# A change to a kernel

A Trainium2 kernel in raw Bass. Each change is traced through the code before it is run; then its result is given, and at the end why.

## The inputs

The reference program's inputs, by name, type and shape:

~~~text
x: float32 [16, 128, 128]
cond_1024: float32 [16, 128]
fside_BxSx3_0: float32 [16, 128, 3]
L0_cond_norm1_w: float32 [128]
L0_cond_qkv_w: float32 [384, 128]
L0_cond_q_norm_w: float32 [8]
L0_cond_k_norm_w: float32 [8]
L0_cond_proj_w: float32 [128, 128]
L0_cond_proj_b: float32 [128]
L0_cond_norm2_w: float32 [128]
L0_cond_w1: float32 [341, 128]
L0_cond_w3: float32 [341, 128]
L0_cond_w2: float32 [128, 341]
L0_cond_ada_w: float32 [768, 128]
L0_cond_ada_b: float32 [768]
L1_cond_norm_g: float32 [128]
L1_cond_norm_b: float32 [128]
L1_cond_Wq: float32 [128, 128]
L1_cond_bq: float32 [128]
L1_cond_Wk: float32 [128, 128]
L1_cond_bk: float32 [128]
L1_cond_Wv: float32 [128, 128]
L1_cond_bv: float32 [128]
L1_cond_emb_W: float32 [128, 256]
L1_cond_emb_b: float32 [256]
L1_cond_sn_g: float32 [128]
L1_cond_sn_b: float32 [128]
L1_cond_out_W: float32 [128, 128]
L1_cond_out_b: float32 [128]
~~~

## The kernel

This version passes the check below. Parts that the changes do not touch are left out, as marked.

~~~python
import math
import numpy as np
import concourse.bass as bass
from concourse import mybir
from concourse.alu_op_type import AluOpType as ALU
from contextlib import ExitStack
F32 = mybir.dt.float32
BF16 = mybir.dt.bfloat16
I32 = mybir.dt.int32
ACT = mybir.ActivationFunctionType
X_AXIS = mybir.AxisListType.X
B, T, D = 16, 128, 128
H = 16
DH = D // H
ROPE = DH // 6 * 6
AXES = ROPE // 2
FFN = int(2 * (4 * D) / 3)
FC = -(-FFN // 128)
# ... lines 19 to 28 left out
PAIRS = H // 2
VW = 32
EPS0, EPS1 = 1e-6, 1e-5
SCALE = DH ** -0.5
MAGIC = 0x5F3759DF
ROUND = 1.5 * 2.0 ** 23
TWO_PI_A = 6.28125
TWO_PI_B = float(np.float32(round((2 * math.pi - TWO_PI_A) * 2 ** 21) / 2 ** 21))
TWO_PI_C = 2 * math.pi - TWO_PI_A - TWO_PI_B
# ... lines 38 to 43 stand in the diff
    return not isinstance(b, int) or 0 <= b < B
def wait(eng, sem, value):
    if not isinstance(value, int) or value > 0:
        eng.wait_ge(sem, value)
def pipeline(eng, body, first, last, end, start):
    last = first + (last - first) // 2 * 2
# ... lines 50 to 56 left out
def steps(eng, body, next_body=None):
    pipeline(eng, body, 3, B - LEAD, B - 1, -LEAD)
    for t in (B - 1, B):
        if next_body is not None:
            next_body(t - B - 1, (t - B - 1) % 2)
        body(t, t % 2)
def at(t, k):
    return isinstance(t, int) and t == k
# ... lines 65 to 68 left out
def dit_then_linear_attention(nc, x, cond, pos, norm1_w, qkv_w, q_norm_w, k_norm_w, proj_w, proj_b,
                              norm2_w, w1, w3, w2, ada_w, ada_b, norm_g, norm_b, Wq, bq, Wk, bk, Wv,
                              bv, emb_W, emb_b, sn_g, sn_b, out_W, out_b, out):
    ctx = ExitStack()
    with ctx:
        def sb(name, shape, dt=F32):
            return ctx.enter_context(nc.sbuf_tensor(name, shape, dt))
        def sem(name):
            return ctx.enter_context(nc.semaphore(name))
        ident = sb("ident", [128, 128])
        identb = sb("identb", [128, 128], BF16)
        ones = sb("ones", [1, 128])
        blocks = sb("blocks", [128, 128])
# ... lines 82 to 88 stand in the diff
        qkv_n = sb("qkv_n", [128, 3, D])
        proj_n = sb("proj_n", [128, D])
        w1_n = sb("w1_n", [128, FC, D])
        w3_n = sb("w3_n", [128, FC, D])
        w2_n = sb("w2_n", [128, FC * 128])
        ada_n = sb("ada_n", [128, 6, D])
        emb_n = sb("emb_n", [128, 2 * D])
        lin_n = sb("lin_n", [128, 3, D])
        outw_n = sb("outw_n", [128, D])
        adaT = sb("adaT", [128, 6 * D])
        qkvT = sb("qkvT", [128, 3 * D])
        projT = sb("projT", [128, D])
        w1T = sb("w1T", [128, FC * 128])
        w3T = sb("w3T", [128, FC * 128])
        w2T = sb("w2T", [128, FC, D])
        lin = sb("lin", [128, 3, D])
        outw = sb("outw", [128, D])
        nbb = sb("nbb", [128, 128])
        bias_qv = sb("bias_qv", [128, 2 * D])
        bias_k = sb("bias_k", [128, 1])
        par = sb("par", [128, NROW])
        condT = sb("condT", [128, B])
        csilu = sb("csilu", [128, B])
        ctanh = sb("ctanh", [128, B])
        modr = sb("modr", [128, 6, B])
        embr = sb("embr", [128, 2, B])
        mods = sb("mods", [128, B, NMOD])
# ... lines 116 to 119 left out
        rope = sb("rope", [128, B, TBL])
        big = sb("big", [128, B, D])
        ms = sb("ms", [128, B])
        ry = sb("ry", [128, B])
        rt = sb("rt", [128, B])
        rstd_x = sb("rstd_x", [128, B])
# ... lines 126 to 139 left out
        kT = [sb(f"kT{p}", [128, PAIRS, 2, T], BF16) for p in range(2)]
        nmax = [sb(f"nmax{p}", [128, H]) for p in range(2)]
        mparts = sb("mparts", [128, 128], BF16)
# ... lines 143 to 145 left out
        vpad = [sb(f"vpad{p}", [128, H, VW]) for p in range(2)]
# ... lines 147 to 173 left out
        qs = two("qs", UNIT, H, DH)
        qe = two("qe", UNIT, H, DH)
        qsum = sb("qsum", [128, UNIT, H])
        qrec = two("qrec", UNIT, H)
        qx = two("qx", UNIT, H, DH)
# ... lines 179 to 183 left out
        hs = two("hs", UNIT * T)
        hg = two("hg", UNIT, T)
        res = sb("res", [128, B, D])
# ... lines 187 to 195 stand in the diff
        consts = sem("consts")
        padded = sem("padded")
        seeded = sem("seeded")
        stored = sem("stored")
        pt = sem("pt")
        pv_v = sem("pv_v")
        pv_a = sem("pv_a")
        pv_g = sem("pv_g")
# ... lines 204 to 287 left out
        d_rstd = sem("d_rstd")
        d_late = sem("d_late")
        d_th = sem("d_th")
# ... lines 291 to 303 stand in the diff
            def did(ins):
                nonlocal n
                n += 1
                ins.then_inc(sm, 1)
                v.wait_ge(sm, n)
            did(nc.vector.tensor_scalar(t_.bitcast(I32), s_.bitcast(I32), 1, None, ALU.logical_shift_right))
            did(nc.vector.tensor_scalar(y_.bitcast(I32), t_.bitcast(I32), -1.0, float(MAGIC), ALU.mult, ALU.add))
            for _ in range(3):
                did(nc.vector.tensor_tensor(t_, y_, y_, ALU.mult))
                did(nc.vector.scalar_tensor_tensor(t_, t_, -0.5, s_, ALU.mult, ALU.mult))
                did(nc.vector.scalar_tensor_tensor(y_, t_, 1.5, y_, ALU.add, ALU.mult))
            return n
# ... lines 316 to 321 left out
        def blocks_gpsimd(g):
            q = nc.gpsimd
            def normed(src, mean, rstd, centred, made, used):
                def step(t, p):
                    u, xs_ = t, xs2[p]
                    if not is_unit(u):
                        return
                    wait(g, used, u - 1)
                    x_ = src[:, pair(u), :]
                    if mean is not None:
                        q.tensor_tensor(xs_[:, :, :], x_, mean[:, pair(u)].unsqueeze(2).to_broadcast([128, UNIT, D]),
                                        ALU.subtract).then_inc(centred, 1)
                        g.wait_ge(centred, u + 1)
                        x_ = xs_[:, :, :]
                    q.tensor_tensor(xs_[:, :, :], x_, rstd[:, pair(u)].unsqueeze(2).to_broadcast([128, UNIT, D]),
                                    ALU.mult).then_inc(made, 1)
# ... lines 338 to 388 left out
            def c_step(t, p):
# ... lines 390 to 393 left out
                if is_unit(t + 1):
# ... lines 395 to 397 left out
                    q.tensor_tensor(qs[p1][:, :, :, :], qvb[p1][:, :, 0:D].rearrange("p u (h d) -> p u h d", d=DH),
                                    qmax[p1][:, :, :].unsqueeze(3).to_broadcast([128, UNIT, H, DH]), ALU.subtract).then_inc(c_qs, 1)
                if is_unit(t):
                    g.wait_ge(c_qrec, t + 1)
                    wait(g, c_qxTp, t - 1)
                    q.tensor_tensor(qx[p][:, :, :, :], qe[p][:, :, :, :],
                                    qrec[p][:, :, :].unsqueeze(3).to_broadcast([128, UNIT, H, DH]), ALU.mult).then_inc(c_qx, 1)
# ... lines 405 to 418 left out
        def blocks_scalar(a, start=None):
# ... lines 420 to 425 left out
            def b_step(t, p):
                def tanh(c):
                    u = t + 1
                    if is_unit(u):
                        a.wait_ge(b_gu, FC * u + c + 1)
                        wait(a, b_y, FC * (u - 1) + c + 1)
                        q.activation(th[c][:, :], bank[GU_BANK[c]][:, 0:UNIT * T], ACT.Tanh, scale=0.5).then_inc(b_th, 1)
                if is_unit(t + 2):
                    a.wait_ge(b_xsT, t + 3)
                    wait(a, b_gu, FC * (t + 1))
# ... lines 436 to 443 left out
            def c_step(t, p):
# ... lines 445 to 458 left out
                if is_unit(t):
                    a.wait_ge(c_qxTp, t + 1)
                    wait(a, c_yp, t - 1)
                    q.activation(flat(qxT[p]), bank[6][:, 0:UNIT * D], ACT.Copy).then_inc(c_qxT, 1)
# ... lines 463 to 503 left out
        def blocks_vector(v, start=None):
# ... lines 505 to 577 left out
            def c_step(t, p):
# ... lines 579 to 593 left out
                if is_unit(t + 2):
# ... lines 595 to 598 left out
                    q.tensor_tensor(qvb[p][:, :, :], bank[2 + p][:, :].rearrange("p (u f) -> p u f", f=2 * D),
                                    bias_qv[:, :].unsqueeze(1).to_broadcast([128, UNIT, 2 * D]), ALU.add).then_inc(c_qvb, 1)
                if is_unit(t + 1):
                    v.wait_ge(c_qe, t + 2)
                    q.tensor_reduce(qsum[:, :, :], qe[p1][:, :, :, :], X_AXIS, ALU.add).then_inc(c_qsum, 1)
                if is_unit(t + 2):
                    u = t + 2
                    v.wait_ge(c_qvb, u + 1)
                    q.tensor_reduce(qmax[p][:, :, :], qvb[p][:, :, 0:D].rearrange("p u (h d) -> p u h d", d=DH),
                                    X_AXIS, ALU.max).then_inc(c_qmax, 1)
                    v.wait_ge(c_k, u + 1)
                    q.tensor_reduce(kmax[:, :], bank[1][:, 0:UNIT * T].rearrange("p (u t) -> p u t", t=T),
                                    X_AXIS, ALU.max, negate=True).then_inc(c_km, 1)
# ... lines 612 to 619 left out
                if is_unit(t + 2):
# ... lines 621 to 623 left out
                    q.tensor_scalar(knb[p][:, :], kmax[:, :], bias_k[:, 0:1], bias_k[:, 0:1], ALU.subtract, ALU.add).then_inc(c_nb, 1)
# ... lines 625 to 641 left out
        def blocks_tensor(e, start=None):
# ... lines 643 to 647 left out
            def b_step(t, p):
                def hidden(c):
                    u = t + 1
                    if is_unit(u):
# ... lines 652 to 656 left out
                        wait(e, b_ff, FC * (u - 1) + c + 1)
# ... lines 658 to 660 left out
                def back(c):
                    if is_unit(t):
                        e.wait_ge(b_ff, FC * t + c + 1)
# ... lines 664 to 687 left out
            def c_step(t, p):
# ... lines 689 to 718 left out
                if is_unit(t + 2):
                    u = t + 2
                    wait(e, c_kx, u)
                    q.matmul(bank[1][:, 0:UNIT * T], lin[:, 2, :], flat(hT2[p]), start=True, stop=True).then_inc(c_k, 1)
# ... lines 723 to 731 left out
            def d_step(t, p):
# ... lines 733 to 737 left out
                if is_unit(t + 1):
# ... lines 739 to 741 left out
                    q.matmul(bank[2 + p1][:, 0:UNIT * T], outw[:, :], hs[p1][:, :], start=True, stop=True).then_inc(d_op, 1)
                if is_unit(t):
                    e.wait_ge(d_hg, t + 1)
                    wait(e, s_res, t - 1)
                    turned(bank[4 + p], lambda j: hg[p][:, j, :], d_hgT)
            e.wait_ge(c_y, U)
# ... lines 748 to 759 stand in the diff
                sp.dma_start(wn[0:LAST, FC - 1, :], w[(FC - 1) * 128:FFN, :]).then_inc(ld_rest, 16)
            sp.dma_start(w2_n[:, 0:FFN], w2).then_inc(ld_rest, 16)
            sp.dma_start(emb_n[:, :], emb_W).then_inc(ld_rest, 16)
            for i, w in enumerate((Wq, Wv, Wk)):
                sp.dma_start(lin_n[:, i, :], w).then_inc(ld_rest, 16)
            sp.dma_start(outw_n[:, :], out_W).then_inc(ld_rest, 16)
            sp.dma_start(bqv[:, 0:D], bq.rearrange("(a n) -> a n", a=1)).then_inc(ld_rest, 16)
            sp.dma_start(bqv[:, D:2 * D], bv.rearrange("(a n) -> a n", a=1)).then_inc(ld_rest, 16)
            with sp.Fori(0, NG) as g:
                sp.wait_ge(s_res, (g + 1) * (GRP // UNIT))
                sp.dma_start(out[bass.ds(g * GRP, GRP), :, :].rearrange("b t f -> t b f"),
                             res[:, bass.ds(g * GRP, GRP), :]).then_inc(stored, 16)
            sp.wait_ge(stored, 16 * NG)
# ... lines 773 to 805 stand in the diff
                    w_e = qkw[:, s:s + 1, e:ROPE:2].to_broadcast([128, B, AXES])
                    w_o = qkw[:, s:s + 1, 1 - e:ROPE:2].to_broadcast([128, B, AXES])
# ... lines 808 to 816 stand in the diff
                    return
                wait(g, s_parts, PARTS * (b - 2) + PARTS)
                g.wait_ge(s_qk, b + 1)
                f4 = rope[:, bass.ds(b, 1), :].rearrange("p a (u s d) -> p (a u) s d", u=2, s=2)
                qk4 = qk[p][:, :, :].rearrange("p (s h) d -> p s h d", s=2)
                rot4 = rot[p][:, :, :].rearrange("p (s h) d -> p s h d", s=2)
                pa4 = partner[:, :, :].rearrange("p (s h) d -> p s h d", s=2)
                q.tensor_tensor(rot4, qk4, f4[:, 0, :, :].unsqueeze(2).to_broadcast([128, 2, H, DH]), ALU.mult)
                for e in range(2):
                    last = q.tensor_tensor(pa4[:, :, :, e::2], qk4[:, :, :, 1 - e:ROPE:2],
                                           f4[:, 1, :, e:ROPE:2].unsqueeze(2).to_broadcast([128, 2, H, AXES]), ALU.mult)
                last.then_inc(s_rot, 1)
                g.wait_ge(s_rot, ROT * b + 1)
                q.tensor_tensor(rot[p][:, :, 0:ROPE], rot[p][:, :, 0:ROPE], partner[:, :, :], ALU.add).then_inc(s_rot, 1)
                g.wait_ge(s_ss, SEED * b + SEED)
                y_, s_, t_ = qv_y[p][:, :], qv_s[p][:, :], qv_t[:, :]
                for k in range(3):
                    q.tensor_tensor(t_, y_, y_, ALU.mult).then_inc(s_newton, 1)
                    g.wait_ge(s_newton, NEWT * b + 4 * k + 1)
                    q.tensor_tensor(t_, t_, s_, ALU.mult).then_inc(s_newton, 1)
                    g.wait_ge(s_newton, NEWT * b + 4 * k + 2)
                    q.tensor_tensor(t_, three_halves[:, :], t_, ALU.subtract).then_inc(s_newton, 1)
                    g.wait_ge(s_newton, NEWT * b + 4 * k + 3)
                    q.tensor_tensor(y_, y_, t_, ALU.mult).then_inc(s_newton, 1)
                    g.wait_ge(s_newton, NEWT * b + 4 * k + 4)
                g.wait_ge(s_rot, ROT * b + 2)
                q.tensor_tensor(rot[p][:, :, :], rot[p][:, :, :],
                                qv_y[p][:, :].unsqueeze(2).to_broadcast([128, 2 * H, DH]), ALU.mult).then_inc(s_rot, 1)
            g.wait_ge(pv_g, 13)
            steps(g, step)
            blocks_gpsimd(g)
# ... lines 848 to 880 stand in the diff
                    if is_seq(t):
                        a.wait_ge(s_e, NC * t + c + 1)
                        wait(a, s_o, NC * (t - 1) + c + 1)
                        q.activation(probs[c][:, :, :].rearrange("p h t -> p (h t)"), bank[E_BANK[c % 2]][:, :],
                                     ACT.Exp, scale=SCALE).then_inc(s_p, 1)
                def stacked(k):
# ... lines 887 to 890 left out
                    js = slice(PAIRS // 2, PAIRS)
                    if k == 0:
                        a.wait_ge(s_st, 2 * b + 2)
                        wait(a, s_e, NC * (b - 2) + NC)
                        q.activation(qT[q1][:, js, :], sb_[:, 0, :, :], ACT.Copy)
                    elif k == 1:
                        q.activation(kT[q1][0:64, js, 0, :], sb_[0:64, 1, :, :], ACT.Copy)
                    else:
                        q.activation(kT[q1][64:128, js, 1, :], sb_[64:128, 1, :, :], ACT.Copy).then_inc(s_st1, 1)
# ... lines 900 to 914 left out
                if is_seq(t + 4):
                    b = t + 4
                    q.activation(hT[q0][:, :], bank[W_BANK][:, 0:T], ACT.Identity,
                                 bias=mods[:, bass.ds(b, 1), S1:S1 + 1].rearrange("p a f -> p (a f)"),
                                 scale=mods[:, bass.ds(b, 1), A1:A1 + 1].rearrange("p a f -> p (a f)")).then_inc(s_hT, 1)
                if is_seq(t):
                    a.wait_ge(s_mTp, t + 1)
                    wait(a, s_e, NC * (t - 2) + NC)
                    q.activation(mT[q0][:, :], bank[E_BANK[0]][:, 0:T // 2].bitcast(BF16), ACT.Copy).then_inc(s_mT, 1)
                stacked(1)
                stacked(2)
                if is_seq(t + 4):
# ... lines 927 to 929 left out
                    q.activation(qk2[q0][:, :, :].rearrange("p h d -> p (h d)"), bank[W_BANK][:, 0:2 * D], ACT.Square).then_inc(s_sq, 1)
                if is_seq(t - 1):
# ... lines 932 to 934 left out
                    q.activation(oT[:, :], bank[P_BANK][:, 0:T], ACT.Copy).then_inc(s_oT, 1)
                exp(0)
                if is_seq(t + 4):
                    b = t + 4
                    wait(a, s_rot, ROT * (b - 2) + 1)
                    q.activation(qk[q0][:, :, :].rearrange("p h d -> p (h d)"), bank[W_BANK][:, 0:2 * D], ACT.Copy).then_inc(s_qk, 1)
# ... lines 941 to 945 left out
                if is_seq(t - 1):
                    b = t - 1
                    q.activation(pr[:, :], bank[P_BANK][:, 0:T], ACT.Identity,
                                 bias=mods[:, bass.ds(b, 1), GB1:GB1 + 1].rearrange("p a f -> p (a f)"),
                                 scale=mods[:, bass.ds(b, 1), G1:G1 + 1].rearrange("p a f -> p (a f)")).then_inc(s_pr, 1)
                if is_seq(t + 4):
                    b = t + 4
                    q.activation(vall[:, bass.ds(b, 1), :].rearrange("p a f -> p (a f)"), bank[W_BANK][:, 2 * D:3 * D],
                                 ACT.Copy).then_inc(s_vall, 1)
# ... lines 955 to 957 left out
                if is_seq(t):
                    b = t
# ... lines 960 to 966 stand in the diff
            q = nc.vector
            n = 0
            def did(ins):
                nonlocal n
                n += 1
                ins.then_inc(pv_v, 1)
# ... lines 973 to 984 stand in the diff
            did(q.tensor_scalar(turns[:, :], turns[:, :], -ROUND, None, ALU.add))
            did(q.scalar_tensor_tensor(r0, turns[:, :], -TWO_PI_A, posn[:, :], ALU.mult, ALU.add))
            did(q.scalar_tensor_tensor(r0, turns[:, :], -TWO_PI_B, r0, ALU.mult, ALU.add))
            did(q.scalar_tensor_tensor(r0, turns[:, :], -TWO_PI_C, r0, ALU.mult, ALU.add))
            did(q.scalar_tensor_tensor(r1, r0, -1.0, r0, ALU.mult, ALU.max))
# ... lines 990 to 1036 stand in the diff
                    if is_seq(t + 1):
                        b = t + 1
                        v.wait_ge(s_s, NC * b + c + 1)
                        if c == 0:
                            wait(v, s_mp, b - 1)
                        q.tensor_reduce(nmax[q1][:, c * HPC:(c + 1) * HPC],
                                        bank[S_BANK[c % 2]][:, :].rearrange("p (h t) -> p h t", t=T),
                                        X_AXIS, ALU.max, negate=True).then_inc(s_max, 1)
                def cut(k):
# ... lines 1046 to 1048 left out
                    both = parts[q0][:, :, :, :].rearrange("p s h (k d) -> p (s h) k d", d=DH)
                    pq = parts[q0][:, 0, :, :].rearrange("p h (k d) -> p h k d", d=DH)
                    pk = parts[q0][:, 1, :, :].rearrange("p h (k d) -> p h k d", d=DH)
# ... lines 1052 to 1063 left out
                def seed(k):
# ... lines 1065 to 1067 left out
                    if k == 0:
                        v.wait_ge(s_sq, b + 1)
                        wait(v, s_newton, NEWT * (b - 2) + NEWT)
                        q.tensor_reduce(qv_ms[q0][:, :], qk2[q0][:, :, :], X_AXIS, ALU.add).then_inc(s_ss, 1)
                    else:
                        v.wait_ge(s_ss, SEED * b + k)
                    if k == 1:
                        q.tensor_scalar(qv_s[q0][:, :], qv_ms[q0][:, :], 0.5 / DH, 0.5 * EPS0, ALU.mult, ALU.add).then_inc(s_ss, 1)
# ... lines 1076 to 1085 left out
                if is_seq(t - 1):
# ... lines 1087 to 1089 left out
                    q.reciprocal(rsum[:, :], oq[:, :, DH:DH + 1].rearrange("p h a -> p (h a)")).then_inc(s_rec, 1)
                if is_seq(t + 5):
                    b = t + 5
                    wait(v, s_xsT, b - 1)
                    q.tensor_scalar(xs[q1][:, :], xin[:, bass.ds(b, 1), :].rearrange("p a f -> p (a f)"),
                                    rstd_x[:, bass.ds(b, 1)], None, ALU.mult).then_inc(s_xs, 1)
                if is_seq(t - 1):
# ... lines 1097 to 1099 left out
                    q.tensor_tensor(o[:, :, :], bank[O_BANK][:, :].rearrange("p (h w) -> p h w", w=VW)[:, :, 0:DH],
                                    rsum[:, :].unsqueeze(2).to_broadcast([128, H, DH]), ALU.mult).then_inc(s_on, 1)
# ... lines 1102 to 1105 left out
                if is_seq(t + 2):
# ... lines 1107 to 1113 left out
                    q.tensor_copy(kT[q0][64:128, js, 1, :], sb_[64:128, 1, :, :]).then_inc(s_st0, 1)
# ... lines 1115 to 1120 left out
                if is_seq(t - 1):
                    b = t - 1
                    v.wait_ge(s_prT, b + 1)
                    q.tensor_tensor(x1[:, bass.ds(b, 1), :].rearrange("p a f -> p (a f)"), bank[P_BANK][:, 0:D],
                                    xin[:, bass.ds(b, 1), :].rearrange("p a f -> p (a f)"), ALU.add).then_inc(s_x1, 1)
# ... lines 1126 to 1133 left out
                if is_seq(t + 1):
# ... lines 1135 to 1137 left out
                    q.tensor_copy(mparts[:, 0:H], nmax[q1][:, :]).then_inc(s_mh, 1)
                    v.wait_ge(s_mh, b + 1)
                    q.tensor_tensor(mparts[:, H:2 * H], nmax[q1][:, :], mparts[:, 0:H], ALU.subtract).then_inc(s_mp, 1)
# ... lines 1141 to 1186 stand in the diff
                    if not is_seq(t):
                        return
                    if c == 0:
                        e.wait_ge(s_mT, t + 1)
                    wait(e, s_p, NC * t + c - 1)
                    for i in range(HPC):
                        h = c * HPC + i
                        dst = bank[E_BANK[c % 2]][:, i * T:(i + 1) * T]
                        q.matmul(dst, kT[q0][:, h // 2, h % 2, :], qT[q0][:, h // 2, :], start=True, stop=False)
                        last = q.matmul(dst, sel[:, h, :], mT[q0][:, :], start=False, stop=True)
# ... lines 1197 to 1222 left out
                def stack(half):
# ... lines 1224 to 1231 left out
                    src = parts[q0 if half == 0 else q1]
                    for s in range(2):
                        for j in range(PAIRS // 2):
                            h = half * (H // 2) + 2 * j
                            at = (s * PAIRS // 2 + j) * T // 2
# ... lines 1237 to 1240 left out
                if is_seq(t + 4):
# ... lines 1242 to 1244 left out
                    q.transpose(bank[W_BANK][:, 0:T], xs[q0][:, :], ident[:, :]).then_inc(s_xsT, 1)
                stack(1)
                scores(1)
                if is_seq(t):
                    e.wait_ge(s_mp, t + 1)
                    wait(e, s_p, NC * t - 1)
                    q.transpose(bank[E_BANK[0]][:, 0:T // 2].bitcast(BF16), mparts[:, :], identb[:, :]).then_inc(s_mTp, 1)
# ... lines 1252 to 1257 left out
                if is_seq(t + 4):
                    b = t + 4
                    e.wait_ge(s_hT, b + 1)
                    q.matmul(bank[W_BANK][:, 0:3 * D], hT[q0][:, :], qkvT[:, :], start=True, stop=True).then_inc(s_qkv, 1)
                weighted(0)
                if is_seq(t - 1):
# ... lines 1264 to 1266 left out
                    q.transpose(bank[P_BANK][:, 0:T], o[:, :, :].rearrange("p h d -> p (h d)"), ident[:, :]).then_inc(s_oTp, 1)
# ... lines 1268 to 1270 left out
                if is_seq(t - 1):
                    b = t - 1
                    e.wait_ge(s_oT, b + 1)
                    q.matmul(bank[P_BANK][:, 0:T], projT[:, :], oT[:, :], start=True, stop=True).then_inc(s_proj, 1)
# ... lines 1275 to 1277 left out
                if is_seq(t - 1):
                    b = t - 1
                    e.wait_ge(s_pr, b + 1)
                    q.transpose(bank[P_BANK][:, 0:D], pr[:, :], ident[:, :]).then_inc(s_prT, 1)
                values(0)
# ... lines 1283 to 1289 stand in the diff
        'L0_cond_ada_b', 'L1_cond_norm_g', 'L1_cond_norm_b', 'L1_cond_Wq', 'L1_cond_bq', 'L1_cond_Wk', 'L1_cond_bk',
        'L1_cond_Wv', 'L1_cond_bv', 'L1_cond_emb_W', 'L1_cond_emb_b', 'L1_cond_sn_g', 'L1_cond_sn_b', 'L1_cond_out_W',
        'L1_cond_out_b']
# ... lines 1293 to 1307 left out
~~~

## The check

Each version is built for the chip and then run in the instruction-level simulator with its race detector on. The run must end, and the outputs must be finite and agree with the reference within bounds. A version can fail by a data race, a semaphore race, a deadlock, NaN or inf, wrong values, a read of memory that it has not written, or a refusal by the build. The simulator fills memory that was never written with NaN and refuses most reads of bytes that still belong to an earlier tile. The race detector takes semaphore waits and drains, with what follows from them, as order. Queue order serves between TensorE's matmuls and transposes, except in the row-tile case below; on another engine it does not order a compute instruction's write after an earlier compute instruction's read, whatever the distance. It also counts as data races, when nothing orders them, two engines on one PSUM bank and 32-partition quadrant, reads included; two matmuls from different row tiles of one tiling mode into one bank and quadrant; and two Pool instructions in which different Q7 cores both read or both write the same 16 partitions, the cores being counted from each operand's start partition. A wait on an engine's compute instruction covers its earlier compute instructions. Most reads of SBUF or PSUM bytes last written under another tensor's name are refused, padding included.

## Change 1, to the kernel above

~~~diff
--- before.py
+++ after.py
@@ -38,6 +38,8 @@
 PI_BELOW = 3.1415925
 A1, S1, G1, GB1, A2, S2, G2, A3, S3, GATE, GO, NMOD = range(12)
 R_ADA, R_N1, R_PB, R_N2, R_NG, R_NB, R_BK, R_EB, R_SG, R_SB, R_OB, NROW = 0, 6, 7, 8, 9, 10, 11, 12, 14, 15, 16, 17
+FIRST_ROWS = 7
+HEAD_B = 4
 TBL = 4 * DH
 LEAD = 5
 def is_seq(b):
@@ -82,7 +84,8 @@
         sel = sb("sel", [128, H, 128], BF16)
         xin = sb("xin", [128, B, D])
         cond_n = sb("cond_n", [B, D])
-        params_n = sb("params_n", [NROW, D])
+        params_a = sb("params_a", [FIRST_ROWS, D])
+        params_b = sb("params_b", [NROW - FIRST_ROWS, D])
         bqv = sb("bqv", [1, 2 * D])
         posn = sb("posn", [128, B * AXES])
         qkw = sb("qkw", [128, 2, DH])
@@ -187,9 +190,12 @@
         bank = [ctx.enter_context(nc.psum_tensor(f"bank{i}", [128, 512], F32)) for i in range(8)]
         S_BANK, E_BANK, STACK_BANK, P_BANK, O_BANK, W_BANK = (0, 1), (2, 3), 4, 5, 6, 7
         GU_BANK, F_BANK, FT_BANK, X_BANK = (0, 1, 4), 5, 6, 7
+        ld_head = sem("ld_head")
         ld_x = sem("ld_x")
+        ld_first = sem("ld_first")
         ld_small = sem("ld_small")
         ld_ada = sem("ld_ada")
+        ld_proj = sem("ld_proj")
         ld_qkv = sem("ld_qkv")
         ld_pos = sem("ld_pos")
         ld_rest = sem("ld_rest")
@@ -291,13 +297,12 @@
         d_xc = sem("d_xc")
         d_xs = sem("d_xs")
         d_xsT = sem("d_xsT")
-        N_CSILU, N_NBB, N_DONE = 10 + 2 + 11 + 1 + 10 + 2, 10 + 2 + 11 + 1 + 10 + 3, 10 + 2 + 11 + 1 + 10 + 3 + 7
         NEWT, ROT, PARTS, SEED = 12, 3, 6, 4
         RSTEPS, LSTEPS = 14, 14
-        N_SIN = 1
-        N_SMALL, N_REST = 16 * 12, 16 * 12
-        P_COND, P_ADA, P_QKV, P_MOD, P_W1, P_W3, P_W2, P_BIAS, P_EMB = range(1, 10)
-        V_ANG, V_COND = 8, 10
+        N_FIRST, N_SMALL, N_REST = 16 * 3, 16 * 9, 16 * 12
+        P_COND, P_ADA, P_QKV, P_MOD, P_MODS, P_PAR, P_W1, P_W3, P_W2, P_BIAS = range(1, 11)
+        A_SQUARE, A_SIN, A_QKV, A_SQUARES, A_TANH, A_DONE = 1, 2, 3, 4, 5, 10
+        V_COND, V_ADA, V_ANG, V_MOD, V_RSTD, V_RSTDS, V_MODS, V_LIN, V_DONE = 2, 4, 12, 15, 28, 41, 50, 54, 60
         block = ctx.enter_context(nc.Block())
         def rsqrt(v, sm, base, y_, s_, t_):
             n = base
@@ -748,12 +753,14 @@
             units(e, d_step, 2)
         @block.sync
         def _(sp):
-            sp.dma_start(cond_n[:, :], cond).then_inc(ld_small, 16)
-            for row, v, n in ((R_ADA, ada_b, 6), (R_N1, norm1_w, 1), (R_PB, proj_b, 1), (R_N2, norm2_w, 1),
-                              (R_NG, norm_g, 1), (R_NB, norm_b, 1), (R_BK, bk, 1), (R_EB, emb_b, 2),
-                              (R_SG, sn_g, 1), (R_SB, sn_b, 1), (R_OB, out_b, 1)):
-                sp.dma_start(params_n[row:row + n, :], v.rearrange("(a n) -> a n", a=n)).then_inc(ld_small, 16)
+            sp.dma_start(cond_n[:, :], cond).then_inc(ld_first, 16)
+            for row, v, n in ((R_ADA, ada_b, 6), (R_N1, norm1_w, 1)):
+                sp.dma_start(params_a[row:row + n, :], v.rearrange("(a n) -> a n", a=n)).then_inc(ld_first, 16)
             sp.dma_start(qkv_n[:, :, :], qkv_w.rearrange("(c p) f -> p c f", p=128)).then_inc(ld_qkv, 16)
+            for row, v, n in ((R_PB, proj_b, 1), (R_N2, norm2_w, 1), (R_NG, norm_g, 1), (R_NB, norm_b, 1),
+                              (R_BK, bk, 1), (R_EB, emb_b, 2), (R_SG, sn_g, 1), (R_SB, sn_b, 1), (R_OB, out_b, 1)):
+                row -= FIRST_ROWS
+                sp.dma_start(params_b[row:row + n, :], v.rearrange("(a n) -> a n", a=n)).then_inc(ld_small, 16)
             wait(sp, padded, 3)
             for w, wn in ((w1, w1_n), (w3, w3_n)):
                 sp.dma_start(wn[:, 0:FC - 1, :], w[0:(FC - 1) * 128, :].rearrange("(c p) f -> p c f", p=128)).then_inc(ld_rest, 16)
@@ -773,33 +780,36 @@
         @block.gpsimd
         def _(g):
             q = nc.gpsimd
+            q.memset(ident[:, :], 0.0).then_inc(consts, 1)
+            g.wait_ge(consts, 1)
+            q.affine_select(out=ident[:, :], in_=ident[:, :], compare_op=ALU.not_equal, fill=1.0, base=0,
+                            pattern=[[-1, 128]], channel_multiplier=1).then_inc(consts, 1)
             q.memset(w1_n[:, FC - 1, :], 0.0).then_inc(padded, 1)
             q.memset(w3_n[:, FC - 1, :], 0.0).then_inc(padded, 1)
             q.memset(w2_n[:, FFN:], 0.0).then_inc(padded, 1)
-            q.memset(ident[:, :], 0.0).then_inc(consts, 1)
-            q.memset(identb[:, :], 0.0).then_inc(consts, 1)
-            q.memset(sel[:, :, :], 0.0).then_inc(consts, 1)
-            q.memset(blocks[:, :], 1.0).then_inc(consts, 1)
+            q.memset(identb[:, :], 0.0)
+            q.memset(sel[:, :, :], 0.0)
+            q.memset(blocks[:, :], 1.0)
             q.memset(ones[:, :], 1.0)
             q.memset(three_halves[:, :], 1.5).then_inc(consts, 1)
-            g.wait_ge(consts, 5)
-            for m in (ident, identb):
-                q.affine_select(out=m[:, :], in_=m[:, :], compare_op=ALU.not_equal, fill=1.0, base=0,
-                                pattern=[[-1, 128]], channel_multiplier=1).then_inc(consts, 1)
-            for k in (0, 1):
-                q.affine_select(out=sel[:, :, :], in_=sel[:, :, :], compare_op=ALU.not_equal, fill=1.0,
-                                base=-H * k, pattern=[[-1, H], [0, 128]], channel_multiplier=1).then_inc(consts, 1)
-                g.wait_ge(consts, 8 + k)
+            g.wait_ge(consts, 3)
+            q.affine_select(out=identb[:, :], in_=identb[:, :], compare_op=ALU.not_equal, fill=1.0, base=0,
+                            pattern=[[-1, 128]], channel_multiplier=1)
             bl = blocks[:, :].rearrange("p (a b) -> p a b", b=DH)
             q.affine_select(out=bl, in_=bl, compare_op=ALU.is_ge, fill=0.0, base=0,
                             pattern=[[-DH, H], [0, DH]], channel_multiplier=1).then_inc(consts, 1)
-            g.wait_ge(consts, 10)
+            g.wait_ge(consts, 4)
             q.affine_select(out=bl, in_=bl, compare_op=ALU.is_ge, fill=0.0, base=DH - 1,
                             pattern=[[DH, H], [0, DH]], channel_multiplier=-1).then_inc(consts, 1)
-            g.wait_ge(pv_a, N_SIN)
             g.wait_ge(ld_pos, 48)
+            for s in range(2):
+                own, other = s * DH, 2 * DH + s * DH
+                q.tensor_copy(rope[:, :, own + ROPE:own + DH],
+                              qkw[:, s:s + 1, ROPE:DH].to_broadcast([128, B, DH - ROPE])).then_inc(pv_g, 1)
+                q.memset(rope[:, :, other + ROPE:other + DH], 0.0).then_inc(pv_g, 1)
+            g.wait_ge(pv_a, A_SIN)
             q.tensor_scalar(nsin[:, :, :], sincos[:, 0, :, :], -1.0, 1.0, ALU.mult, ALU.mult).then_inc(pv_g, 1)
-            g.wait_ge(pv_g, 1)
+            g.wait_ge(pv_g, 5)
             for s in range(2):
                 for e in range(2):
                     own, other = s * DH, 2 * DH + s * DH
@@ -808,9 +818,10 @@
                     q.tensor_tensor(rope[:, :, own + e:own + ROPE:2], sincos[:, 1, :, :], w_e, ALU.mult).then_inc(pv_g, 1)
                     sn = sincos[:, 0, :, :] if e else nsin[:, :, :]
                     q.tensor_tensor(rope[:, :, other + e:other + ROPE:2], sn, w_o, ALU.mult).then_inc(pv_g, 1)
-                q.tensor_copy(rope[:, :, own + ROPE:own + DH],
-                              qkw[:, s:s + 1, ROPE:DH].to_broadcast([128, B, DH - ROPE])).then_inc(pv_g, 1)
-                q.memset(rope[:, :, other + ROPE:other + DH], 0.0).then_inc(pv_g, 1)
+            for k in range(2):
+                g.wait_ge(consts, 5 + k)
+                q.affine_select(out=sel[:, :, :], in_=sel[:, :, :], compare_op=ALU.not_equal, fill=1.0,
+                                base=-H * k, pattern=[[-1, H], [0, 128]], channel_multiplier=1).then_inc(consts, 1)
             def step(t, p):
                 b = t + 4
                 if not is_seq(b):
@@ -848,33 +859,37 @@
         @block.scalar
         def _(a):
             q = nc.scalar
-            for i in range(4):
-                a.dma_start(xin[:, 4 * i:4 * i + 4, :], x[4 * i:4 * i + 4, :, :].rearrange("b t f -> t b f")).then_inc(ld_x, 16)
             a.dma_start(ada_n[:, :, :], ada_w.rearrange("(c p) f -> p c f", p=128)).then_inc(ld_ada, 16)
+            rows = slice(0, HEAD_B)
+            a.dma_start(xin[:, rows, :], x[rows, :, :].rearrange("b t f -> t b f")).then_inc(ld_head, 16)
             a.dma_start(posn[:, :].rearrange("p (b c) -> p b c", c=AXES), pos.rearrange("b t c -> t b c")).then_inc(ld_pos, 16)
             for s, w in enumerate((q_norm_w, k_norm_w)):
                 a.dma_start(qkw[:, s, :], w.partition_broadcast(128)).then_inc(ld_pos, 16)
-            a.dma_start(proj_n[:, :], proj_w).then_inc(ld_ada, 16)
+            rows = slice(HEAD_B, B)
+            a.dma_start(xin[:, rows, :], x[rows, :, :].rearrange("b t f -> t b f")).then_inc(ld_x, 16)
+            a.dma_start(proj_n[:, :], proj_w).then_inc(ld_proj, 16)
+            a.wait_ge(ld_head, 16)
+            q.activation(big[:, 0:HEAD_B, :], xin[:, 0:HEAD_B, :], ACT.Square).then_inc(pv_a, 1)
             a.wait_ge(pv_v, V_ANG)
             q.activation(sincos[:, :, :, :].rearrange("p s b c -> p (s b c)"),
                          ang[:, :, :].rearrange("p s n -> p (s n)"), ACT.Sin).then_inc(pv_a, 1)
-            a.wait_ge(ld_x, 64)
-            q.activation(big[:, :, :], xin[:, :, :], ACT.Square).then_inc(pv_a, 1)
-            a.wait_ge(pt, P_ADA)
-            q.activation(adaT[:, 0:512], bank[1][:, :], ACT.Copy).then_inc(pv_a, 1)
-            q.activation(adaT[:, 512:768], bank[2][:, 0:256], ACT.Copy).then_inc(pv_a, 1)
-            q.activation(projT[:, :], bank[2][:, 256:384], ACT.Copy).then_inc(pv_a, 1)
-            a.wait_ge(pv_v, V_COND)
-            q.activation(ctanh[:, :], condT[:, :], ACT.Tanh, scale=0.5).then_inc(pv_a, 1)
-            a.wait_ge(pt, P_W1)
-            q.activation(w1T[:, :], bank[5][:, 0:FC * 128], ACT.Copy).then_inc(pv_a, 1)
-            a.wait_ge(pt, P_W3)
-            q.activation(w3T[:, :], bank[6][:, 0:FC * 128], ACT.Copy).then_inc(pv_a, 1)
-            a.wait_ge(pt, P_W2)
-            q.activation(w2T[:, :, :].rearrange("p c f -> p (c f)"), bank[7][:, 0:FC * 128], ACT.Copy, scale=0.5).then_inc(pv_a, 1)
-            q.activation(outw[:, :], outw_n[:, :], ACT.Copy, scale=0.5).then_inc(pv_a, 1)
-            a.wait_ge(seeded, 5)
-            a.wait_ge(pv_v, N_DONE)
+            a.wait_ge(pt, P_QKV)
+            q.activation(qkvT[:, :], bank[3][:, 0:3 * D], ACT.Copy).then_inc(pv_a, 1)
+            a.wait_ge(ld_x, 16)
+            q.activation(big[:, HEAD_B:, :], xin[:, HEAD_B:, :], ACT.Square).then_inc(pv_a, 1)
+            def prepare_weights():
+                a.wait_ge(pv_v, V_COND)
+                q.activation(ctanh[:, :], condT[:, :], ACT.Tanh, scale=0.5).then_inc(pv_a, 1)
+                a.wait_ge(pt, P_W1)
+                q.activation(w1T[:, :], bank[5][:, 0:FC * 128], ACT.Copy).then_inc(pv_a, 1)
+                a.wait_ge(pt, P_W3)
+                q.activation(w3T[:, :], bank[6][:, 0:FC * 128], ACT.Copy).then_inc(pv_a, 1)
+                a.wait_ge(pt, P_W2)
+                q.activation(w2T[:, :, :].rearrange("p c f -> p (c f)"), bank[2][:, 0:FC * 128], ACT.Copy, scale=0.5).then_inc(pv_a, 1)
+                q.activation(projT[:, :], bank[2][:, FC * 128:FC * 128 + 128], ACT.Copy).then_inc(pv_a, 1)
+                q.activation(outw[:, :], outw_n[:, :], ACT.Copy, scale=0.5).then_inc(pv_a, 1)
+                a.wait_ge(seeded, 5)
+            a.wait_ge(pv_v, V_MOD)
             def step(t, p):
                 q1, q0 = (p + 1) % 2, p
                 def exp(c):
@@ -960,7 +975,13 @@
                     a.wait_ge(s_o, NC * b + NC)
                     wait(a, s_oq, b)
                     q.activation(oT4[:, :], bank[O_BANK][:, :], ACT.Copy).then_inc(s_oT4, 1)
-            steps(a, step, blocks_scalar(a))
+            def step_with_preparation(t, p):
+                step(t, p)
+                if at(t, -4):
+                    prepare_weights()
+                if at(t, 0):
+                    a.wait_ge(pv_v, V_MODS)
+            steps(a, step_with_preparation, blocks_scalar(a))
             blocks_scalar(a, 0)
         @block.vector
         def _(v):
@@ -973,12 +994,23 @@
                 v.wait_ge(pv_v, n)
             for p in range(2):
                 q.memset(parts[p][:, :, :, :].rearrange("p s h d -> p (s h d)").bitcast(F32), 0.0)
-                q.memset(kT[p][:, :, :, :].rearrange("p j s t -> p (j s t)").bitcast(F32), 0.0)
-                q.memset(vpad[p][:, :, :], 0.0).then_inc(seeded, 1)
-            q.memset(mparts[:, :].bitcast(F32), 0.0).then_inc(seeded, 1)
-            v.wait_ge(seeded, 3)
-            for p in range(2):
-                q.memset(vpad[p][:, :, DH:DH + 1], 1.0).then_inc(seeded, 1)
+            q.memset(kT[0][:, :, :, :].rearrange("p j s t -> p (j s t)").bitcast(F32), 0.0)
+            def constant_parts():
+                q.memset(kT[1][:, :, :, :].rearrange("p j s t -> p (j s t)").bitcast(F32), 0.0)
+                for p in range(2):
+                    q.memset(vpad[p][:, :, :], 0.0).then_inc(seeded, 1)
+                q.memset(mparts[:, :].bitcast(F32), 0.0).then_inc(seeded, 1)
+                v.wait_ge(seeded, 3)
+                for p in range(2):
+                    q.memset(vpad[p][:, :, DH:DH + 1], 1.0).then_inc(seeded, 1)
+            v.wait_ge(pt, P_COND)
+            did(q.tensor_copy(par[:, 0:FIRST_ROWS], bank[0][:, 0:FIRST_ROWS]))
+            did(q.tensor_copy(condT[:, :], bank[0][:, 32:32 + B]))
+            assert n == V_COND
+            v.wait_ge(pt, P_ADA)
+            did(q.tensor_copy(adaT[:, 0:512], bank[1][:, :]))
+            did(q.tensor_copy(adaT[:, 512:768], bank[2][:, 0:256]))
+            assert n == V_ADA
             v.wait_ge(ld_pos, 48)
             r0, r1 = ang[:, 0, :], ang[:, 1, :]
             did(q.tensor_scalar(turns[:, :], posn[:, :], 1.0 / (2 * math.pi), ROUND, ALU.mult, ALU.add))
@@ -990,47 +1022,55 @@
             did(q.tensor_scalar(r1, r1, -1.0, math.pi / 2, ALU.mult, ALU.add))
             did(q.tensor_scalar(r0, r0, PI_BELOW, -PI_BELOW, ALU.min, ALU.max))
             assert n == V_ANG
-            v.wait_ge(pt, P_COND)
-            did(q.tensor_copy(par[:, :], bank[0][:, 0:NROW]))
-            did(q.tensor_copy(condT[:, :], bank[0][:, 32:32 + B]))
-            assert n == V_COND
-            v.wait_ge(pv_a, 2)
-            did(q.tensor_reduce(ms[:, :], big[:, :, :], X_AXIS, ALU.add))
-            did(q.tensor_scalar(ms[:, :], ms[:, :], 1.0 / D, EPS0, ALU.mult, ALU.add))
-            n = rsqrt(v, pv_v, n, rstd_x[:, :], ms[:, :], rt[:, :])
-            v.wait_ge(pt, P_QKV)
-            did(q.tensor_copy(qkvT[:, :], bank[3][:, 0:3 * D]))
             v.wait_ge(pt, P_MOD)
-            did(q.tensor_tensor(modr[:, :, :], bank[4][:, 0:6 * B].rearrange("p (c b) -> p c b", b=B),
-                                par[:, R_ADA:R_ADA + 6].unsqueeze(2).to_broadcast([128, 6, B]), ALU.add))
+            did(q.tensor_tensor(modr[:, 0:2, :], bank[4][:, 0:2 * B].rearrange("p (c b) -> p c b", b=B),
+                                par[:, R_ADA:R_ADA + 2].unsqueeze(2).to_broadcast([128, 2, B]), ALU.add))
             did(q.tensor_scalar(mods[:, :, A1], modr[:, 1, :], 1.0, par[:, R_N1:R_N1 + 1], ALU.add, ALU.mult))
             did(q.tensor_copy(mods[:, :, S1], modr[:, 0, :]))
-            did(q.tensor_copy(mods[:, :, G1], modr[:, 2, :]))
-            did(q.tensor_scalar(mods[:, :, GB1], modr[:, 2, :], par[:, R_PB:R_PB + 1], None, ALU.mult))
-            did(q.tensor_scalar(mods[:, :, A2], modr[:, 4, :], 1.0, par[:, R_N2:R_N2 + 1], ALU.add, ALU.mult))
-            did(q.tensor_copy(mods[:, :, S2], modr[:, 3, :]))
-            did(q.tensor_copy(mods[:, :, G2], modr[:, 5, :]))
-            did(q.tensor_copy(mods[:, :, GATE], condT[:, :]))
-            did(q.tensor_scalar(mods[:, :, GO], condT[:, :], par[:, R_OB:R_OB + 1], None, ALU.mult))
-            v.wait_ge(pv_a, 6)
-            did(q.scalar_tensor_tensor(csilu[:, :], ctanh[:, :], 1.0, condT[:, :], ALU.add, ALU.mult))
-            did(q.tensor_scalar(csilu[:, :], csilu[:, :], 0.5, None, ALU.mult))
-            assert n == N_CSILU
-            did(q.tensor_scalar(nbb[:, :], par[:, R_NB:R_NB + 1].to_broadcast([128, 128]), 1.0, None, ALU.mult))
-            assert n == N_NBB
-            v.wait_ge(ld_rest, N_REST)
-            did(q.tensor_scalar(lin[:, :, :], lin_n[:, :, :], par[:, R_NG:R_NG + 1], None, ALU.mult))
-            v.wait_ge(pt, P_BIAS)
-            did(q.tensor_copy(bias_qv[:, :], bank[3][:, 0:2 * D]))
-            did(q.tensor_tensor(bias_k[:, :], bank[3][:, 2 * D:2 * D + 1], par[:, R_BK:R_BK + 1], ALU.add))
-            v.wait_ge(pt, P_EMB)
-            did(q.tensor_tensor(embr[:, :, :], bank[4][:, 0:2 * B].rearrange("p (c b) -> p c b", b=B),
-                                par[:, R_EB:R_EB + 2].unsqueeze(2).to_broadcast([128, 2, B]), ALU.add))
-            did(q.tensor_scalar(mods[:, :, A3], embr[:, 0, :], 1.0, par[:, R_SG:R_SG + 1], ALU.add, ALU.mult))
-            did(q.tensor_scalar(mods[:, :, S3], embr[:, 0, :], 1.0, par[:, R_SB:R_SB + 1], ALU.add, ALU.mult))
-            did(q.tensor_tensor(mods[:, :, S3], mods[:, :, S3], embr[:, 1, :], ALU.add))
-            assert n == N_DONE
-            v.wait_ge(pv_g, 13)
+            assert n == V_MOD
+            def input_rstd(rows):
+                nonlocal n
+                did(q.tensor_reduce(ms[:, rows], big[:, rows, :], X_AXIS, ALU.add))
+                did(q.tensor_scalar(ms[:, rows], ms[:, rows], 1.0 / D, EPS0, ALU.mult, ALU.add))
+                n = rsqrt(v, pv_v, n, rstd_x[:, rows], ms[:, rows], rt[:, rows])
+            v.wait_ge(pv_a, A_SQUARE)
+            input_rstd(slice(0, HEAD_B))
+            assert n == V_RSTD
+            def other_rstd():
+                v.wait_ge(pv_a, A_SQUARES)
+                input_rstd(slice(HEAD_B, B))
+                assert n == V_RSTDS
+            def other_modulations():
+                v.wait_ge(pt, P_PAR)
+                did(q.tensor_copy(par[:, FIRST_ROWS:], bank[3][:, 0:NROW - FIRST_ROWS]))
+                did(q.tensor_tensor(modr[:, 2:6, :], bank[0][:, 2 * B:6 * B].rearrange("p (c b) -> p c b", b=B),
+                                    par[:, R_ADA + 2:R_ADA + 6].unsqueeze(2).to_broadcast([128, 4, B]), ALU.add))
+                did(q.tensor_copy(mods[:, :, G1], modr[:, 2, :]))
+                did(q.tensor_scalar(mods[:, :, GB1], modr[:, 2, :], par[:, R_PB:R_PB + 1], None, ALU.mult))
+                did(q.tensor_scalar(mods[:, :, A2], modr[:, 4, :], 1.0, par[:, R_N2:R_N2 + 1], ALU.add, ALU.mult))
+                did(q.tensor_copy(mods[:, :, S2], modr[:, 3, :]))
+                did(q.tensor_copy(mods[:, :, G2], modr[:, 5, :]))
+                did(q.tensor_copy(mods[:, :, GATE], condT[:, :]))
+                did(q.tensor_scalar(mods[:, :, GO], condT[:, :], par[:, R_OB:R_OB + 1], None, ALU.mult))
+                assert n == V_MODS
+            def style():
+                v.wait_ge(pv_a, A_TANH)
+                did(q.scalar_tensor_tensor(csilu[:, :], ctanh[:, :], 1.0, condT[:, :], ALU.add, ALU.mult))
+                did(q.tensor_scalar(csilu[:, :], csilu[:, :], 0.5, None, ALU.mult))
+                did(q.tensor_scalar(nbb[:, :], par[:, R_NB:R_NB + 1].to_broadcast([128, 128]), 1.0, None, ALU.mult))
+                v.wait_ge(ld_rest, N_REST)
+                did(q.tensor_scalar(lin[:, :, :], lin_n[:, :, :], par[:, R_NG:R_NG + 1], None, ALU.mult))
+                assert n == V_LIN
+            def biases():
+                v.wait_ge(pt, P_BIAS)
+                did(q.tensor_copy(bias_qv[:, :], bank[3][:, 0:2 * D]))
+                did(q.tensor_tensor(bias_k[:, :], bank[3][:, 2 * D:2 * D + 1], par[:, R_BK:R_BK + 1], ALU.add))
+                did(q.tensor_tensor(embr[:, :, :], bank[3][:, 3 * D:3 * D + 2 * B].rearrange("p (c b) -> p c b", b=B),
+                                    par[:, R_EB:R_EB + 2].unsqueeze(2).to_broadcast([128, 2, B]), ALU.add))
+                did(q.tensor_scalar(mods[:, :, A3], embr[:, 0, :], 1.0, par[:, R_SG:R_SG + 1], ALU.add, ALU.mult))
+                did(q.tensor_scalar(mods[:, :, S3], embr[:, 0, :], 1.0, par[:, R_SB:R_SB + 1], ALU.add, ALU.mult))
+                did(q.tensor_tensor(mods[:, :, S3], mods[:, :, S3], embr[:, 1, :], ALU.add))
+                assert n == V_DONE
             def step(t, p):
                 q0, q1 = p, (p + 1) % 2
                 def rowmax(c):
@@ -1141,46 +1181,60 @@
                 seed(3)
                 if at(t, B - LEAD + 1):
                     early_seed(v, b_rstd, rstd1)
-            steps(v, step, blocks_vector(v))
+            def step_with_preparation(t, p):
+                step(t, p)
+                for k, prepare in ((-5, constant_parts), (-4, other_rstd), (-4, other_modulations),
+                                   (-4, style), (-2, biases)):
+                    if at(t, k):
+                        prepare()
+            steps(v, step_with_preparation, blocks_vector(v))
             blocks_vector(v, 0)
         @block.tensor
         def _(e):
             q = nc.tensor
-            e.wait_ge(consts, 11)
-            e.wait_ge(ld_small, N_SMALL)
-            q.transpose(bank[0][:, 0:NROW], params_n[:, :], ident[0:NROW, 0:NROW])
+            e.wait_ge(consts, 2)
+            e.wait_ge(ld_first, N_FIRST)
+            q.transpose(bank[0][:, 0:FIRST_ROWS], params_a[:, :], ident[0:FIRST_ROWS, 0:FIRST_ROWS])
             q.transpose(bank[0][:, 32:32 + B], cond_n[:, :], ident[0:B, 0:B]).then_inc(pt, 1)
-            e.wait_ge(ld_ada, 32)
+            e.wait_ge(ld_ada, 16)
             for c in range(6):
-                q.transpose(bank[1 + c // 4][:, c % 4 * 128:c % 4 * 128 + 128], ada_n[:, c, :], ident[:, :])
-            q.transpose(bank[2][:, 256:384], proj_n[:, :], ident[:, :]).then_inc(pt, 1)
+                last = q.transpose(bank[1 + c // 4][:, c % 4 * 128:c % 4 * 128 + 128], ada_n[:, c, :], ident[:, :])
+            last.then_inc(pt, 1)
             e.wait_ge(ld_qkv, 16)
             for c in range(3):
                 last = q.transpose(bank[3][:, c * 128:c * 128 + 128], qkv_n[:, c, :], ident[:, :])
             last.then_inc(pt, 1)
-            e.wait_ge(pv_v, V_COND)
-            e.wait_ge(pv_a, 4)
-            for c in range(6):
-                last = q.matmul(bank[4][:, c * B:(c + 1) * B], adaT[:, c * 128:c * 128 + 128], condT[:, :], start=True, stop=True)
-            last.then_inc(pt, 1)
-            e.wait_ge(ld_rest, N_REST)
-            for k, src in ((5, w1_n), (6, w3_n)):
+            e.wait_ge(pv_v, V_ADA)
+            for cs, dst in (((0, 1), bank[4]), ((2, 3, 4, 5), bank[0])):
+                for c in cs:
+                    last = q.matmul(dst[:, c * B:(c + 1) * B], adaT[:, c * 128:c * 128 + 128], condT[:, :], start=True, stop=True)
+                last.then_inc(pt, 1)
+            e.wait_ge(pv_a, A_QKV)
+            def prepare_weights():
+                e.wait_ge(ld_small, N_SMALL)
+                q.transpose(bank[3][:, 0:NROW - FIRST_ROWS], params_b[:, :],
+                            ident[0:NROW - FIRST_ROWS, 0:NROW - FIRST_ROWS]).then_inc(pt, 1)
+                e.wait_ge(ld_rest, N_REST)
+                for k, src in ((5, w1_n), (6, w3_n)):
+                    for c in range(FC):
+                        last = q.transpose(bank[k][:, c * 128:c * 128 + 128], src[:, c, :], ident[:, :])
+                    last.then_inc(pt, 1)
                 for c in range(FC):
-                    last = q.transpose(bank[k][:, c * 128:c * 128 + 128], src[:, c, :], ident[:, :])
+                    q.transpose(bank[2][:, c * 128:c * 128 + 128], w2_n[:, c * 128:c * 128 + 128], ident[:, :])
+                e.wait_ge(ld_proj, 16)
+                q.transpose(bank[2][:, FC * 128:FC * 128 + 128], proj_n[:, :], ident[:, :]).then_inc(pt, 1)
+                e.wait_ge(seeded, 5)
+                e.wait_ge(consts, 4)
+                e.wait_ge(pv_v, V_MOD)
+            def prepare_biases():
+                e.wait_ge(pv_v, V_LIN)
+                q.matmul(bank[3][:, 0:2 * D], nbb[:, :], lin_n[:, 0:2, :].rearrange("p c f -> p (c f)"), start=True, stop=False)
+                q.matmul(bank[3][:, 0:2 * D], ones[:, :], bqv[:, :], start=False, stop=True)
+                q.matmul(bank[3][:, 2 * D:2 * D + 1], lin_n[:, 2, :], nbb[:, 0:1], start=True, stop=True)
+                for c in range(2):
+                    last = q.matmul(bank[3][:, 3 * D + c * B:3 * D + (c + 1) * B], emb_n[:, c * 128:c * 128 + 128], csilu[:, :],
+                                    start=True, stop=True)
                 last.then_inc(pt, 1)
-            for c in range(FC):
-                last = q.transpose(bank[7][:, c * 128:c * 128 + 128], w2_n[:, c * 128:c * 128 + 128], ident[:, :])
-            last.then_inc(pt, 1)
-            e.wait_ge(pv_v, N_NBB)
-            q.matmul(bank[3][:, 0:2 * D], nbb[:, :], lin_n[:, 0:2, :].rearrange("p c f -> p (c f)"), start=True, stop=False)
-            q.matmul(bank[3][:, 0:2 * D], ones[:, :], bqv[:, :], start=False, stop=True)
-            q.matmul(bank[3][:, 2 * D:2 * D + 1], lin_n[:, 2, :], nbb[:, 0:1], start=True, stop=True).then_inc(pt, 1)
-            for c in range(2):
-                last = q.matmul(bank[4][:, c * B:(c + 1) * B], emb_n[:, c * 128:c * 128 + 128], csilu[:, :], start=True, stop=True)
-            last.then_inc(pt, 1)
-            e.wait_ge(pv_v, N_DONE)
-            e.wait_ge(pv_a, 10)
-            e.wait_ge(seeded, 5)
             def step(t, p):
                 q0, q1 = p, (p + 1) % 2
                 def weighted(c):
@@ -1283,7 +1337,19 @@
                 values(1)
                 values(2)
                 values(3)
-            steps(e, step, blocks_tensor(e))
+            def step_with_preparation(t, p):
+                step(t, p)
+                if at(t, -4):
+                    prepare_weights()
+                if at(t, -2):
+                    prepare_biases()
+                if at(t, -2):
+                    e.wait_ge(pv_v, V_MODS)
+                if at(t, -1):
+                    e.wait_ge(pv_v, V_DONE)
+                    e.wait_ge(pv_a, A_DONE)
+                    e.wait_ge(consts, 7)
+            steps(e, step_with_preparation, blocks_tensor(e))
             blocks_tensor(e, 0)
 _INS = ['x', 'cond_1024', 'fside_BxSx3_0', 'L0_cond_norm1_w', 'L0_cond_qkv_w', 'L0_cond_q_norm_w', 'L0_cond_k_norm_w',
         'L0_cond_proj_w', 'L0_cond_proj_b', 'L0_cond_norm2_w', 'L0_cond_w1', 'L0_cond_w3', 'L0_cond_w2', 'L0_cond_ada_w',
~~~

### Trace

1. Hunks in order.
 - Constants `FIRST_ROWS = 7` and `HEAD_B = 4`; `params_n` becomes `params_a` and `params_b`, about 512 more bytes per partition.
 - New semaphores `ld_head`, `ld_first`, `ld_proj`; new P_, A_ and V_ marks.
 - Sync queue: parameter loads split, `qkv_n` moved earlier.
 - Pool: `consts` and `pv_g` renumbered, the `sel` selects last.
 - Scalar: loads reordered, squares split, weight copies moved after step -4.
 - Vector: `adaT` copies here; setup split over steps -5, -4 and -2.
 - Tensor: weight transposes after step -4, biases after -2; banks 0, 2, 3 reused.

2. DMA counts. `ld_first`: cond plus two rows is 48 = `16 * 3`. `ld_small`: nine vectors, 144. Their rows 7..16, less 7, fill rows 0..9 of `params_b` once (R_EB takes two). `ld_rest`: two for w1, two for w3, w2, emb, three lin, outw, two bqv, which is 12. `ld_pos` 48, `ld_ada` 16, `ld_proj` 16. Each wait is for the full sum of its semaphore.

3. Pool `consts`. Ident memset gives 1 (waited), its select 2. The unsignalled memsets of `identb`, `sel`, `blocks`, `ones` precede `three_halves` at 3; the wait for 3 covers them. `identb` is then selected unsignalled, `bl` gives 4, waited, then 5. `sel` waits 5, gives 6, waits 6, gives 7. Is `identb` finished for its reader? `e.wait_ge(consts, 4)` follows its select, and a wait covers earlier instructions. Tensor needs `ident` at 2, `ones` by 4, `sel` at step 0 after `consts, 7`. Closed.

4. `pv_g`: two tail writes for each s make 4, nsin 5, `g.wait_ge(pv_g, 5)`, then 8 products reach 13. Vector drops its own wait for 13; the printed `rope` readers are in the Pool step, behind `g.wait_ge(pv_g, 13)`.

5. `pt`: cond 1, ada 2, qkv 3, bank 4 matmuls 4, bank 0 matmuls 5, params_b 6, w1 7, w3 8, w2 with proj 9 (one increment on the proj transpose), biases 10. These equal P_COND through P_BIAS. `pv_a`: square 1, sin 2, qkvT 3, squares 4, tanh 5, w1T 6, w3T 7, w2T 8, projT 9, outw 10 = A_DONE.

6. `pv_v`: par, condT 2; two adaT copies 4; eight angle operations (the old V_ANG was 8 from zero) 12; modr, A1, S1 15. `input_rstd` is 2 plus 2 plus 9 = 13: 28, later 41. `other_modulations` has nine: 50. `style` four: 54. `biases` six: 60. All asserts hold, and `nonlocal n` is declared where n is assigned.

7. Early bank reuse. Bank 0 holds columns 0..6 and 32..47; matmuls c = 2..5 write 32..95. Could vector still be reading? `e.wait_ge(pv_v, V_ADA)` is 4, past both copies, and past the adaT reads of banks 1 and 2. Vector reads bank 4 at pt 4 while tensor writes bank 0: separate banks. Bank 3 is read by scalar for qkvT; tensor waits `A_QKV` before writing params_b there. Bank 2 receives 3*128 + 128 = 512 columns, exactly one bank.

8. Could the main loop enter a bank still holding setup data?
 - Bank 7 (W) is no longer used by setup.
 - Bank 4 (stack): read before V_MOD, waited by tensor at the end of step -4. The `is_seq(t + 2)` consumer of half 0 with `kT[q0]` puts sequence 0 at step -2; the guard inside `stack` is left out.
 - Banks 0 and 1 (scores): `rowmax` works on t + 1, so step -1; tensor waits `V_MODS` at the end of -2, covering the bank 0 read.
 - Banks 2 and 3 first serve mT and E at step 0, after `V_DONE` and `A_DONE` at the end of -1.
 - Banks 5 and 6: scalar's w1T and w3T reads are under A_DONE too; P_BANK starts at step 1.
 
9. Bank 3 within setup: params_b is copied into par at pv_v 42, and `prepare_biases` waits V_LIN = 54 before writing. Its accumulating pair, columns 0..255, completes before `start=True` on column 256 clears bits; the PSUM page of the Trainium skill says the clear leaves data alone. The embedding writes 384..415, and vector reads the same columns.

10. Input split. At step -5 vector reads `xin` and `rstd_x` for b = 0, up to b = 3 at step -2. Scalar waited `ld_head`, vector waited `A_SQUARE`, so the load is ordered through scalar. b = 4 comes at step -1, after `other_rstd` at the end of -4, which waited A_SQUARES and through it `ld_x`. The 4-row boundary fits.

11. Modulations. Scalar's hT at step -4 reads A1 and S1; it waits V_MOD. The later G1 and GB1 writes are other columns of `mods`. Scalar reads G1 with t - 1 at step 1, after `at(t, 0)` waited V_MODS.

12. Constant memory: kT[1], vpad and mparts are written after vector's step -5. Is the unsignalled kT[1] memset covered? It precedes the seeded increments; vector waits 3, scalar and tensor wait 5 at the end of -4. First kT[1] use is for b = 1, steps later. kT[0] and parts precede those too. The vpad writers are left out; scalar's wait for `seeded, 5` moved from before its steps to after -4. With two buffers and consumption at step t, a write at t + 4 would not fit, so an early writer is not indicated by the printed lines.

13. Deadlock test. Tensor at -4 needs xs of b = 0 (vector at -5) and hT (scalar at -4). Vector at -4 seeds b = 0 from s_sq, issued inside scalar's step -4 before its preparation. Vector then waits P_PAR, which tensor emits first after its step; then A_TANH, which needs only V_COND. Scalar waits P_W1..P_W2, whose tensor prerequisites are loads, and `seeded` from vector at -5. Tensor's step -3 waits on W_BANK readers in scalar's step -4, issued before the preparation. At -2 vector's step gets its stack from tensor's step, then waits P_BIAS from `prepare_biases`, which needs V_LIN of vector's -4. Tensor's -1 wait for V_DONE is fed by vector's -2. Pool's `A_SIN` needs V_ANG, which precedes all steps. No cycle.

14. In the register loop `at` returns False for a non-integer t, and the static start runs -5..2, so each preparation is emitted once if the left-out pipeline body walks from `start` to `first`.

15. Operands: transposes of [10,128] with `ident[0:10, 0:10]` start at partition 0; vector operations take one PSUM input each; projT and w2T copies stay in one bank. Legal.

16. Weighing: no fault found. The riskiest access is tensor's reuse of bank 0 for scores while vector may hold the deferred modulations; `if at(t, -2): e.wait_ge(pv_v, V_MODS)` closes it. Left-out guards on vpad and stack leave some doubt. The forecast is a pass.

Verdict before the run: it passes the check (chance of passing: 87 in 100).

### Result

The version passed the check.

## Why change 1 passed

A near version failed with a semaphore race:

~~~text
SemaphoreRace: Activation (I-889) waits for semaphore $100 ld_x >= 16, which can be met by Activation (I-879) (incremented it to 16) and also by Activation (I-883) (incremented it to 32): on hardware the wait may pass after either.
~~~

From that version to this one (the hunks that bear on the fault; 14 others are left out):

~~~diff
--- before.py
+++ after.py
@@ -191,4 +191,5 @@
         S_BANK, E_BANK, STACK_BANK, P_BANK, O_BANK, W_BANK = (0, 1), (2, 3), 4, 5, 6, 7
         GU_BANK, F_BANK, FT_BANK, X_BANK = (0, 1, 4), 5, 6, 7
+        ld_head = sem("ld_head")
         ld_x = sem("ld_x")
         ld_first = sem("ld_first")
@@ -866,5 +862,5 @@
             a.dma_start(ada_n[:, :, :], ada_w.rearrange("(c p) f -> p c f", p=128)).then_inc(ld_ada, 16)
             rows = slice(0, HEAD_B)
-            a.dma_start(xin[:, rows, :], x[rows, :, :].rearrange("b t f -> t b f")).then_inc(ld_x, 16)
+            a.dma_start(xin[:, rows, :], x[rows, :, :].rearrange("b t f -> t b f")).then_inc(ld_head, 16)
             a.dma_start(posn[:, :].rearrange("p (b c) -> p b c", c=AXES), pos.rearrange("b t c -> t b c")).then_inc(ld_pos, 16)
             for s, w in enumerate((q_norm_w, k_norm_w)):
@@ -873,8 +869,5 @@
             a.dma_start(xin[:, rows, :], x[rows, :, :].rearrange("b t f -> t b f")).then_inc(ld_x, 16)
             a.dma_start(proj_n[:, :], proj_w).then_inc(ld_proj, 16)
-            a.wait_ge(pt, P_ADA)
-            q.activation(adaT[:, 0:512], bank[1][:, :], ACT.Copy).then_inc(pv_a, 1)
-            q.activation(adaT[:, 512:768], bank[2][:, 0:256], ACT.Copy).then_inc(pv_a, 1)
-            a.wait_ge(ld_x, 16)
+            a.wait_ge(ld_head, 16)
             q.activation(big[:, 0:HEAD_B, :], xin[:, 0:HEAD_B, :], ACT.Square).then_inc(pv_a, 1)
             a.wait_ge(pv_v, V_ANG)
@@ -883,5 +876,5 @@
             a.wait_ge(pt, P_QKV)
             q.activation(qkvT[:, :], bank[3][:, 0:3 * D], ACT.Copy).then_inc(pv_a, 1)
-            a.wait_ge(ld_x, 32)
+            a.wait_ge(ld_x, 16)
             q.activation(big[:, HEAD_B:, :], xin[:, HEAD_B:, :], ACT.Square).then_inc(pv_a, 1)
             def prepare_weights():
~~~

The place most easily broken is the split load of `xin`. The scalar queue now brings it in with two DMAs, and the early square must wait for the first alone. The version keeps this right by giving each transfer its own semaphore: rows 0..3 end in `.then_inc(ld_head, 16)`, the other rows in `.then_inc(ld_x, 16)`. Then `a.wait_ge(ld_head, 16)` and `a.wait_ge(ld_x, 16)` can each be met by one DMA only.

The near version put both DMAs on `ld_x` and waited for 16 before the first square. The message says that this wait "can be met by Activation (I-879)" and "also by Activation (I-883)"; these are likely the two `xin` loads, since no other printed line increments `ld_x`. The differing lines that touch `ld_x` are the semaphore name on the first load, with the new `ld_head`, and the two waits, formerly `ld_x` at 16 and at 32; the hunk also drops scalar's `adaT` copies, which do not increment or wait for `ld_x`.

The deciding rule comes from the message, and the Trainium skill's DMA page agrees: completion is not FIFO per issuing engine, and with two DMAs in flight on one semaphore an early count can be filled by the later one's engines. The square over `xin[:, 0:HEAD_B, :]` could then read rows that have not landed. Other shared load semaphores, such as `ld_first` at 48, are waited for only at their full sum, which needs every transfer.

The trace in hindsight. The forecast was right. Step 10 comes nearest to the deciding place: it orders the early rows by `ld_head` and the others by `ld_x`. It does not ask what a shared semaphore would do, and step 2 recounts the load semaphores without listing `ld_head` or `ld_x`; one DMA of 16 each closes both.

The counts recompute: `pt` 10, `pv_a` 10, `pv_v` 60, `consts` 7, `pv_g` 13.

Steps 8, 12, 13 and 14 lean partly on left-out lines: the guards in `stack` and `seed`, the `vpad` writers and the body of `pipeline`. The pass settles these doubts for the simulator's check; a chip run is not run.

To carry over. When one load is split into several DMAs so that work can start on the first part, check that each partial wait has a semaphore that only that part increments, or that the other parts' increments are ordered after the wait or after the increments it counts; while the parts are in flight together with no such order, a shared one is sound only when waited for at its full sum.
